# A change to a kernel

A Trainium2 kernel in Tile for eight cores. Each change is traced through the code before it is run; then its result is given, and at the end why.

## The inputs

From the reference program:

~~~python
kernel_name = 'mk_early_fusion_d1_tok_img1024_r4_10bf60'
~~~

The reference program's inputs, by name, type and shape, before any split over the cores:

~~~text
x: bfloat16 [32, 256, 64, 2]
txt: bfloat16 [32, 77, 256]
L0_tok_log_dt: bfloat16 [256]
L0_tok_inv_A_real: bfloat16 [256, 64]
L0_tok_A_imag: bfloat16 [256, 64]
L0_tok_B_ri: bfloat16 [256, 64, 2]
L0_attn_w_attn: bfloat16 [256, 768]
L0_attn_b_attn: bfloat16 [768]
L0_attn_w_proj: bfloat16 [256, 256]
L0_attn_b_proj: bfloat16 [256]
L0_ffn_ln_g: bfloat16 [256]
L0_ffn_ln_b: bfloat16 [256]
L0_ffn_bn_g: bfloat16 [256]
L0_ffn_bn_b: bfloat16 [256]
L0_ffn_bn_mean: bfloat16 [256]
L0_ffn_bn_var: bfloat16 [256]
L0_ffn_Wr: bfloat16 [256, 8]
L0_ffn_br: bfloat16 [8]
L0_ffn_W_down: bfloat16 [8, 256, 64]
L0_ffn_b_down: bfloat16 [8, 64]
L0_ffn_W_up: bfloat16 [8, 64, 256]
L0_ffn_b_up: bfloat16 [8, 256]
~~~

## The kernel

This version passes the check below.

~~~python
from contextlib import ExitStack
import concourse.bass as bass
from concourse import mybir
from concourse.libnrt import PhysicalAddress
from concourse.replica_groups import get_dma_mask_from_physical, logical_to_physical_core_id
ALU = mybir.AluOpType
AF = mybir.ActivationFunctionType
F32 = mybir.dt.float32
BF = mybir.dt.bfloat16
U32 = mybir.dt.uint32
I32 = mybir.dt.int32
ET = mybir.EngineType
PSUM = bass.MemoryType.PSUM
MESH = ("core_a", "core_b", "hbm")
GROUPS = [list(range(8))]
S = 333
SP = 384
NB = 4
CH = [(0, 128), (128, 128), (256, 77)]
PW = 666
LS = 2.0**-28
DMAX = 4e27
RMAX = 4e26
POFF = [0, 333, 538]
EPS = 1e-5
def input_shard_spec():
    return {
        "x": (None, MESH, None, None),
        "txt": (MESH, None, None),
        "L0_tok_log_dt": (MESH,),
        "L0_tok_inv_A_real": (MESH, None),
        "L0_tok_A_imag": (MESH, None),
        "L0_tok_B_ri": (MESH, None, None),
    }
def kernel(tc, ins, outs):
    nc = tc.nc
    V, G, A, T = nc.vector, nc.gpsimd, nc.scalar, nc.tensor
    out = outs[0]
    st = ExitStack()
    cp = st.enter_context(tc.tile_pool(name="const", bufs=1))
    wk = st.enter_context(tc.tile_pool(name="work", bufs=2))
    def ct(name, shape, dt=BF):
        return cp.tile(shape, dt, name=name)
    mm = T.matmul
    A.preload_act_table_set("natural_log_exp_and_others")
    eps1 = ct("eps1", [128, 1], F32)
    V.memset(eps1[:], EPS)
    eps2 = ct("eps2", [128, 1], F32)
    V.memset(eps2[:], EPS * EPS)
    P0 = ct("P0", [32, 257])
    xn = ct("xn", [128, 8, 128])
    xv = ins["x"][:, :, :, :].rearrange("c h n r -> (c h) (n r)").rearrange("(t p) f -> p t f", p=128)
    nc.sync.dma_start(out=P0[:, 0:64], in_=ins["L0_tok_inv_A_real"][:, :])
    nc.scalar.dma_start(out=P0[:, 256:257], in_=ins["L0_tok_log_dt"][:].unsqueeze(1))
    nc.sync.dma_start(out=P0[:, 64:128], in_=ins["L0_tok_A_imag"][:, :])
    nc.scalar.dma_start(out=P0[:, 128:256], in_=ins["L0_tok_B_ri"][:, :, :].rearrange("h n r -> h (n r)"))
    nc.sync.dma_start(out=xn[:, 0:4, :], in_=xv[:, 0:4, :])
    nc.scalar.dma_start(out=xn[:, 4:8, :], in_=xv[:, 4:8, :])
    wa = ct("wa", [128, 2, 768])
    nc.sync.dma_start(out=wa[:], in_=ins["L0_attn_w_attn"][:, :].rearrange("(k p) c -> p k c", p=128))
    txn = ct("txn", [77, NB, 256])
    nc.sync.dma_start(out=txn[:], in_=ins["txt"][:, :, :].rearrange("c s d -> s c d"))
    wp = ct("wp", [128, 2, 256])
    nc.sync.dma_start(out=wp[:], in_=ins["L0_attn_w_proj"][:, :].rearrange("(k p) c -> p k c", p=128))
    wd = ct("wd", [128, 2, 8, 64])
    for k in range(2):
        nc.sync.dma_start(out=wd[:, k], in_=ins["L0_ffn_W_down"][:, k * 128 : (k + 1) * 128, :].rearrange("e p h -> p e h"))
    wu = ct("wu", [65, 8, 256])
    nc.sync.dma_start(out=wu[0:64], in_=ins["L0_ffn_W_up"][:, :, :].rearrange("e h d -> h e d"))
    idf = ct("idf", [128, 128], F32)
    G.memset(idf[:], 1.0)
    G.affine_select(idf[:], idf[:], pattern=[[1, 128]], compare_op=ALU.is_equal, fill=0.0, base=0, channel_multiplier=-1)
    idb = ct("idb", [128, 128])
    G.tensor_copy(idb[:], idf[:])
    vecs = ["L0_attn_b_proj", "L0_ffn_ln_g", "L0_ffn_ln_b", "L0_ffn_bn_g", "L0_ffn_bn_b", "L0_ffn_bn_mean", "L0_ffn_bn_var"]
    vrow = ct("vrow", [20, 128])
    for i, n in enumerate(vecs):
        nc.gpsimd.dma_start(out=vrow[2 * i : 2 * i + 2, :], in_=ins[n][:].rearrange("(k p) -> k p", p=128))
    nc.gpsimd.dma_start(out=vrow[14:20, :], in_=ins["L0_attn_b_attn"][:].rearrange("(k p) -> k p", p=128))
    bdr = ct("bdr", [8, 64])
    nc.gpsimd.dma_start(out=bdr[:], in_=ins["L0_ffn_b_down"][:, :])
    wr = ct("wr", [128, 2, 8])
    nc.gpsimd.dma_start(out=wr[:], in_=ins["L0_ffn_Wr"][:, :].rearrange("(k p) e -> p k e", p=128))
    brb = ct("brb", [128, 8])
    nc.gpsimd.dma_start(out=brb[:], in_=ins["L0_ffn_br"][:].unsqueeze(0).to_broadcast([128, 8]))
    nc.gpsimd.dma_start(out=wu[64:65], in_=ins["L0_ffn_b_up"][:, :].unsqueeze(0))
    o256 = ct("o256", [128, 128])
    G.memset(o256[:], 1.0 / 256)
    cO = ct("cO", [128, 128])
    G.memset(cO[:], -1.0 / 256)
    cI = ct("cI", [128, 128])
    G.tensor_tensor(cI[:], idb[:], cO[:], op=ALU.add)
    o256f = ct("o256f", [128, 128], F32)
    G.memset(o256f[:], 1.0 / 256)
    ones1 = ct("ones1", [128, 1])
    G.memset(ones1[:], 1.0 / 256)
    onesp = ct("onesp", [128, 2, 32])
    G.memset(onesp[:], 0.0)
    G.memset(onesp[:, 0, 0:16], 1.0)
    G.memset(onesp[:, 1, 16:32], 1.0)
    iota8 = ct("iota8", [128, 8], F32)
    G.iota(iota8[:], pattern=[[1, 8]], base=0, channel_multiplier=0, allow_small_or_imprecise_dtypes=True)
    msk = ct("msk", [128, 2], F32)
    mrow = ct("mrow", [128, 8, 16], F32)
    G.memset(mrow[:], 0.0)
    G.memset(mrow[:, 0:8:2, :], 1.0)
    hT = ct("hT", [128, 2, NB, SP])
    G.memset(hT[:, :, :, S:SP], 0.0)
    PT = [ct(f"PT{i}", [128, 2, PW]) for i in range(6)]
    flg = ct("flg", [128, 3, 2 * NB], F32)
    bad = ct("bad", [128, 1], I32)
    xTs, kTs, h2s, hids = [], [], [], []
    for i in range(2):
        xTs.append(ct(f"xT{i}", [128, 2, SP]))
        G.memset(xTs[i][:, :, S:SP], 0.0)
        kTs.append(ct(f"kT{i}", [128, 2, 2, SP]))
        G.memset(kTs[i][:, :, :, S:SP], 0.0)
        h2s.append(ct(f"h2{i}", [128, 2, SP]))
        G.memset(h2s[i][:, :, S:SP], 0.0)
        hids.append(ct(f"hid{i}", [65, SP]))
        G.memset(hids[i][:, S:SP], 0.0)
    send = ct("send", [128, 8, 256])
    recv = ct("recv", [128, 8, 256])
    rgat = [ct(f"rgat{b}", [128, 8, 3, 256]) for b in range(NB)]
    ok = ct("ok", [128, 16], F32)
    G.memset(ok[:], 0.0)
    okall = ct("okall", [128, 8, 16], F32)
    idle = ct("idle", [128, 8, 16], F32)
    was = ct("was", [128, 2, 768])
    vT = ct("vT", [128, 20], F32)
    vTb = ct("vTb", [128, 20])
    bp2 = ct("bp2", [128, 2], F32)
    wds = ct("wds", [128, 2, 8, 65])
    G.memset(wds[:, :, :, 64:65], 0.0)
    gw = ct("gw", [128, 2, 512])
    bd2 = ct("bd2", [65, 8], F32)
    wrf = ct("wrf", [128, 2, 8], F32)
    brf = ct("brf", [128, 8], F32)
    def rsqrt(dst, v, n, tag, bias=None):
        t = wk.tile([128, n], F32, name="ln" + tag)
        if bias is None:
            A.activation(t[:], v, AF.Ln)
        else:
            A.activation(t[:], v, AF.Ln, bias=bias)
        A.activation(dst, t[:], AF.Exp, scale=-0.5)
    with tc.tile_pool(name="psA", bufs=1, space=PSUM) as pa, tc.tile_pool(name="wkA", bufs=1) as wa_pool:
        def at(name, shape, dt=F32):
            return wa_pool.tile(shape, dt, name=name)
        dt_ = at("dt_", [32, 1])
        A.activation(dt_[:], P0[:, 256:257], AF.Exp)
        eA = at("eA", [32, 64])
        A.activation(eA[:], P0[:, 0:64], AF.Exp)
        D = at("D", [32, 4, 64])
        m1 = at("m1", [32, 64])
        b2 = at("b2", [32, 64])
        t0 = at("t0", [32, 64])
        t1 = at("t1", [32, 64])
        V.tensor_scalar(b2[:], P0[:, 64:128], dt_[:], 0.5, op0=ALU.mult, op1=ALU.mult)
        V.tensor_tensor(t1[:], b2[:], b2[:], op=ALU.mult)
        V.tensor_scalar(m1[:], eA[:], dt_[:], 0.5, op0=ALU.mult, op1=ALU.mult)
        V.tensor_scalar(m1[:], m1[:], 1.0, None, op0=ALU.add)
        V.tensor_tensor(t0[:], m1[:], m1[:], op=ALU.mult)
        V.tensor_tensor(t0[:], t0[:], t1[:], op=ALU.add)
        V.reciprocal(t0[:], t0[:])
        V.scalar_tensor_tensor(D[:, 1], b2[:], -2.0, t0[:], op0=ALU.mult, op1=ALU.mult)
        V.tensor_tensor(t1[:], m1[:], t0[:], op=ALU.mult)
        V.tensor_scalar(D[:, 0], t1[:], 2.0, -1.0, op0=ALU.mult, op1=ALU.add)
        V.tensor_copy(D[:, 2:4], P0[:, 128:256].rearrange("p (n r) -> p r n", r=2))
        psD = pa.tile([128, 4, 16], F32, name="psD")
        for k in (2, 3, 0, 1):
            for hh in range(2):
                mm(psD[64 * hh : 64 * hh + 64, k, :], D[:, k, :], idf[0:32, 16 * hh : 16 * hh + 16], start=True, stop=True)
        X = at("X", [128, 3, 17, 16])
        V.memset(X[:, 1, 0, :], 1.0)
        V.memset(X[:, 0, 0, :], 0.0)
        V.memset(X[:, 2, 0, :], 0.0)
        V.tensor_copy(X[:, 1:3, 1, :], psD[:, 0:2, :])
        V.tensor_scalar(X[:, 0, 1, :], psD[:, 1, :], -1.0, None, op0=ALU.mult)
        BB = at("BB", [128, 2, 16])
        V.tensor_scalar(BB[:], psD[:, 2:4, :], 2.0, None, op0=ALU.mult)
        BL = at("BL", [128, 2, 2, 16], BF)
        V.tensor_copy(BL[:, 0], BB[:])
        u0 = at("u0", [128, 2, 16, 16])
        u1 = at("u1", [128, 2, 16, 16])
        def double(Z, base, m):
            a0, a1 = base, base + m
            r = Z[:, 1, a1 - 1, :].unsqueeze(1).unsqueeze(1).to_broadcast([128, 2, m, 16])
            i = Z[:, 2, a1 - 1, :].unsqueeze(1).unsqueeze(1).to_broadcast([128, 2, m, 16])
            V.tensor_tensor(u0[:, :, 0:m, :], Z[:, 1:3, a0:a1, :], r, op=ALU.mult)
            V.tensor_tensor(u1[:, :, 0:m, :], Z[:, 0:2, a0:a1, :], i, op=ALU.mult)
            V.tensor_tensor(Z[:, 1:3, a1 : a1 + m, :], u0[:, :, 0:m, :], u1[:, :, 0:m, :], op=ALU.add)
            V.tensor_scalar(Z[:, 0, a1 : a1 + m, :], Z[:, 2, a1 : a1 + m, :], -1.0, None, op0=ALU.mult)
        for m in (1, 2, 4, 8):
            double(X, 1, m)
        Q = at("Q", [128, 2, 3, 16, 8], BF)
        for g in range(2):
            A.activation(Q[:, g], X[:, :, 0:16, 8 * g : 8 * g + 8], AF.Copy)
        Y = at("Y", [128, 3, 8, 16])
        V.tensor_copy(Y[:, :, 0, :], X[:, :, 16, :])
        for m in (1, 2, 4):
            double(Y, 0, m)
        PB = at("PB", [128, 2, 2, 8, 8], BF)
        for g in range(2):
            V.tensor_copy(PB[:, g], Y[:, 1:3, :, 8 * g : 8 * g + 8])
        VT = [at(f"VT{g}", [128, 2, 8, 128], BF) for g in range(2)]
        tA = [at(f"tA{g}", [128, 7, 32, 8], BF) for g in range(2)]
        tB = [at(f"tB{g}", [128, 7, 32, 8], BF) for g in range(2)]
        def outer(E, g, a0, a1):
            n = a1 - a0
            q12 = Q[:, g, 1:3].rearrange("p r b h -> p (r b) h").unsqueeze(1).to_broadcast([128, n, 32, 8])
            q01 = Q[:, g, 0:2].rearrange("p r b h -> p (r b) h").unsqueeze(1).to_broadcast([128, n, 32, 8])
            pr = PB[:, g, 0, a0 - 1 : a1 - 1, :].unsqueeze(2).to_broadcast([128, n, 32, 8])
            pi = PB[:, g, 1, a0 - 1 : a1 - 1, :].unsqueeze(2).to_broadcast([128, n, 32, 8])
            sl = slice(a0 - 1, a1 - 1)
            E.tensor_tensor(tA[g][:, sl], q12, pr, op=ALU.mult)
            E.tensor_tensor(tB[g][:, sl], q01, pi, op=ALU.mult)
            tv = [t[:, sl].rearrange("p a (r b) h -> p a r (b h)", r=2) for t in (tA[g], tB[g])]
            E.tensor_tensor(VT[g][:, :, a0:a1].rearrange("p r a f -> p a r f"), tv[0], tv[1], op=ALU.add)
        psC = pa.tile([128, 2, 32, 16], F32, name="psC")
        for t in range(8):
            for ri in range(2):
                for hh in range(2):
                    lhs = xn[:, t, :].rearrange("p (n r) -> p r n", r=2)[:, ri, :]
                    rhs = idb[:].rearrange("p (c h) -> p c h", h=32)[:, :, 16 * hh : 16 * hh + 16]
                    mm(psC[64 * hh : 64 * hh + 64, ri, 4 * t : 4 * t + 4, :], lhs, rhs, start=True, stop=True)
        C3 = at("C3", [128, 3, 32, 16], BF)
        A.activation(C3[:, 1:3], psC[:], AF.Copy)
        A.activation(C3[:, 0], psC[:, 1], AF.Copy, scale=-1.0)
        GG = at("GG", [128, 2, 64, 16], BF)
        gA = at("gA", [128, 2, 64, 16], BF)
        gB = at("gB", [128, 2, 64, 16], BF)
        def gmul(E, lt, hs):
            n = hs.stop - hs.start
            br_ = BL[:, lt, 0, hs].unsqueeze(1).to_broadcast([128, 64, n])
            bi_ = BL[:, lt, 1, hs].unsqueeze(1).to_broadcast([128, 64, n])
            E.tensor_tensor(gA[:, lt, :, hs], C3[:, 1:3].rearrange("p r c h -> p (r c) h")[:, :, hs], br_, op=ALU.mult)
            E.tensor_tensor(gB[:, lt, :, hs], C3[:, 0:2].rearrange("p r c h -> p (r c) h")[:, :, hs], bi_, op=ALU.mult)
            E.tensor_tensor(GG[:, lt, :, hs], gA[:, lt, :, hs], gB[:, lt, :, hs], op=ALU.add)
        gmul(G, 0, slice(0, 16))
        w0 = at("w0", [128, 2, 16])
        w1 = at("w1", [128, 2, 16])
        V.tensor_tensor(w0[:], BB[:], Y[:, 1, 7, :].unsqueeze(1).to_broadcast([128, 2, 16]), op=ALU.mult)
        V.tensor_tensor(w1[:], BB[:], Y[:, 2, 7, :].unsqueeze(1).to_broadcast([128, 2, 16]), op=ALU.mult)
        V.tensor_tensor(BL[:, 1, 0], w0[:, 0], w1[:, 1], op=ALU.add)
        V.tensor_tensor(BL[:, 1, 1], w0[:, 1], w1[:, 0], op=ALU.subtract)
        for g in range(2):
            A.activation(VT[g][:, :, 0], Q[:, g, 1:3].rearrange("p r b h -> p r (b h)"), AF.Copy)
        def px(shape, dt=F32):
            return pa.tile(shape, dt, name="px", tag="px")
        psv = px([128, 20])
        mm(psv[:], vrow[:], idb[0:20, 0:20], start=True, stop=True)
        A.activation(vT[:], psv[:], AF.Copy)
        A.activation(vTb[:], psv[:], AF.Copy)
        psm = px([128, 1])
        mm(psm[:], mrow[:].rearrange("p a b -> p (a b)"), o256f[:, 0:1], start=True, stop=True)
        V.tensor_scalar(msk[:, 0:1], psm[:], 2.0, None, op0=ALU.mult)
        V.tensor_scalar(msk[:, 1:2], psm[:], -2.0, 1.0, op0=ALU.mult, op1=ALU.add)
        for k in range(2):
            for n in range(2):
                ps = px([128, 384])
                for kk in range(2):
                    mm(ps[:], (cI if k == kk else cO)[:], wa[:, kk, 384 * n : 384 * n + 384], start=(kk == 0), stop=(kk == 1))
                A.activation(was[:, k, 384 * n : 384 * n + 384], ps[:], AF.Copy)
        psX = px([128, 2, NB, 78], BF)
        for b in range(NB):
            for k in range(2):
                T.transpose(psX[:, k, b, 0:77], txn[:, b, 128 * k : 128 * k + 128], idb[0:77, 0:77])
        A.activation(hT[:, :, :, 256:S], psX[:, :, :, 0:77], AF.Copy)
        for k in range(2):
            A.activation(gw[:, k], wd[:, k].rearrange("p e h -> p (e h)"), AF.Copy, scale=vT[:, 2 + k : 3 + k])
        V1 = [ct(f"V1_{b}", [128, 3, 768]) for b in range(2)]
        for b in range(2):
            A.activation(V1[b][:], vT[:, 0:1].unsqueeze(1).to_broadcast([128, 3, 768]), AF.Copy, scale=0.0)
        outer(V, 0, 1, 8)
        gmul(V, 1, slice(0, 8))
        outer(G, 1, 5, 8)
        outer(V, 1, 1, 5)
        gmul(V, 1, slice(8, 16))
        psK = [[pa.tile([128, 8, 2, 32], F32, name=f"psK{g}{hh}") for hh in range(2)] for g in range(2)]
        for g in range(2):
            for h in range(8):
                for ri in range(2):
                    for hh in range(2):
                        ps = slice(64 * hh, 64 * hh + 64)
                        mm(
                            psK[g][hh][:, h],
                            VT[g][ps, ri].rearrange("p a (b h) -> p h (a b)", h=8)[:, h],
                            GG[ps, :, 32 * ri : 32 * ri + 32, 8 * g + h],
                            start=(ri == 0),
                            stop=(ri == 1),
                        )
            for hh in range(2):
                o = send[:].rearrange("p s f -> p (s f)").rearrange("p (dc l h) -> p dc l h", l=2, h=32)
                o = o[:, :, :, 16 * hh + 8 * g : 16 * hh + 8 * g + 8]
                i = psK[g][hh][:].rearrange("p h l c -> p c l h")
                if hh == 0:
                    A.activation(o, i, AF.Copy)
                else:
                    V.tensor_copy(o, i)
    cc = st.enter_context(tc.collective(replica_groups=GROUPS, shared_outs=[recv[:], okall[:], idle[:]] + [r[:] for r in rgat], sems=3 + 2 * NB))
    inc = cc.remote_dma_broadcast_einops(recv[:], send[:], remote_sem=cc.sems[0], rearrange="R p S f -> S p R f")
    cc.wait_inc(cc.sems[0], inc, acquire=[recv[:]])
    sc = st.enter_context(tc.tile_pool(name="sc", bufs=2, space=PSUM))
    pv = st.enter_context(tc.tile_pool(name="pv", bufs=1, space=PSUM))
    mp = st.enter_context(tc.tile_pool(name="mp", bufs=2, space=PSUM))
    def mtile(shape, dt=F32):
        return mp.tile(shape, dt, name="mt", tag="mt")
    def square(src, tag, eng=V):
        sq = wk.tile([128, 2, SP], BF, name="sq" + tag)
        eng.tensor_tensor(sq[:], src, src, op=ALU.mult)
        return sq
    def stats(pairs, tag, second):
        nb = len(pairs)
        n = 3 * nb
        ps = mtile([128, 2, n])
        for i, (t, q) in enumerate(pairs):
            for j in range(3):
                for w, x in ((0, t), (1, q)):
                    for k in range(2):
                        mm(ps[:, w, 3 * i + j : 3 * i + j + 1], x[:, k, 128 * j : 128 * j + 128], ones1[:], start=(k == 0), stop=(k == 1))
        sm = wk.tile([128, 2, n], F32, name="sm" + tag)
        V.tensor_copy(sm[:], ps[:])
        v = wk.tile([128, n], F32, name="va" + tag)
        V.tensor_tensor(v[:], sm[:, 0], sm[:, 0], op=ALU.mult)
        V.tensor_tensor(v[:], sm[:, 1], v[:], op=ALU.subtract)
        rb = wk.tile([128, n], BF, name="rb" + tag)
        if second:
            V.tensor_scalar(v[:], v[:], 0.0, 1.0 + EPS, op0=ALU.max, op1=ALU.mult)
        else:
            V.tensor_scalar(v[:], v[:], 0.0, None, op0=ALU.max)
        return rb, lambda: rsqrt(rb[:], v[:], n, tag, bias=eps2[:] if second else eps1[:])
    def spread(rb, i):
        R = mtile([128, S])
        for j, (s0, w) in enumerate(CH):
            mm(R[:, s0 : s0 + w], rb[:, 3 * i + j : 3 * i + j + 1].to_broadcast([128, 128]), idb[:, 0:w], start=True, stop=True)
        return R
    def unpack(b):
        V.tensor_copy(
            hT[:, :, b, 0:256].rearrange("p l (r h) -> p l r h", h=32),
            recv[:].rearrange("p r (c l h) -> p c l r h", c=NB, l=2)[:, b],
        )
    qTs = {}
    rbs = {}
    prepared = []
    def late_prep():
        for k in range(2):
            ps = mtile([128, 512])
            for kk in range(2):
                mm(ps[:], (cI if k == kk else cO)[:], gw[:, kk], start=(kk == 0), stop=(kk == 1))
            A.activation(wds[:, k, :, 0:64], ps[:].rearrange("p (e h) -> p e h", h=64), AF.Copy)
        yield 2
        psb = mtile([128, 2])
        for m in range(2):
            for k in range(2):
                mm(psb[:, m : m + 1], wp[:, k, 128 * m : 128 * m + 128], vTb[:, 18 + k : 19 + k], start=(k == 0), stop=(k == 1))
        V.tensor_tensor(bp2[:], psb[:], vT[:, 0:2], op=ALU.add)
        yield 2
        psbd = mtile([64, 8])
        mm(psbd[:], bdr[:], idb[0:8, 0:8], start=True, stop=False, skip_group_check=True)
        for e in range(8):
            for k in range(2):
                mm(psbd[:, e : e + 1], wd[:, k, e, :], vTb[:, 4 + k : 5 + k], start=False, stop=(e == 7 and k == 1), skip_group_check=True)
        V.memset(bd2[64:65, :], 1.0)
        V.tensor_copy(bd2[0:64, :], psbd[:])
        yield 2
        bns = wk.tile([128, 2], F32, name="bns")
        V.tensor_scalar(bns[:], vT[:, 12:14], EPS, None, op0=ALU.add)
        rsqrt(bns[:], bns[:], 2, "bn")
        V.tensor_tensor(bns[:], bns[:], vT[:, 6:8], op=ALU.mult)
        yield 2
        cv = wk.tile([128, 2], F32, name="cv")
        V.tensor_tensor(cv[:], vT[:, 4:6], vT[:, 10:12], op=ALU.subtract)
        V.tensor_tensor(cv[:], cv[:], bns[:], op=ALU.mult)
        V.tensor_tensor(cv[:], cv[:], vT[:, 8:10], op=ALU.add)
        yield 2
        gbn = wk.tile([128, 2], F32, name="gbn")
        V.tensor_tensor(gbn[:], bns[:], vT[:, 2:4], op=ALU.mult)
        wr32 = wk.tile([128, 2, 8], F32, name="wr32")
        V.tensor_copy(wr32[:], wr[:])
        gwr = wk.tile([128, 2, 8], F32, name="gwr")
        for k in range(2):
            V.tensor_scalar(gwr[:, k], wr32[:, k], gbn[:, k : k + 1], None, op0=ALU.mult)
        yield 2
        psr = mtile([128, 16])
        for k in range(2):
            mm(psr[:, 0:8], o256f[:], gwr[:, k], start=(k == 0), stop=(k == 1))
        for k in range(2):
            V.tensor_tensor(wrf[:, k], gwr[:, k], psr[:, 0:8], op=ALU.subtract)
        V.tensor_scalar(wrf[:], wrf[:], 1.0 / S, None, op0=ALU.mult)
        yield 2
        psr2 = mtile([128, 8])
        for k in range(2):
            mm(psr2[:], cv[:, k : k + 1].to_broadcast([128, 128]), wr32[:, k], start=(k == 0), stop=(k == 1))
        V.tensor_tensor(brf[:], psr2[:], brb[:], op=ALU.add)
        yield 2
        prepared.append(True)
    def stats_rest():
        sqs = []
        for b in range(1, NB):
            sqs.append((hT[:, :, b, :], square(hT[:, :, b, :], str(b), G)[:]))
            yield 1
        yield 2
        rb, root = stats(sqs, "r", False)
        root()
        yield 4
        for b in range(1, NB):
            rbs[b] = (rb, b - 1)
    def pre(b):
        h = hT[:, :, b, :]
        xT, kT, v1 = xTs[b % 2], kTs[b % 2], V1[b % 2]
        R = spread(*rbs[b])
        V.tensor_tensor(xT[:, :, 0:S], h[:, :, 0:S], R[:].unsqueeze(1).to_broadcast([128, 2, S]), op=ALU.mult)
        qT = wk.tile([128, 2, S], BF, name="qT")
        kf = wk.tile([128, 2, S], BF, name="kf")
        qTs[b] = qT
        yield 3
        for m in (0, 2, 1, 3):
            ps = mtile([128, S])
            for k in range(2):
                mm(ps[:], was[:, k, 128 * m : 128 * m + 128], xT[:, k, 0:S], start=(k == 0), stop=(k == 1))
            bias = vT[:, 14 + m : 15 + m]
            if m < 2:
                V.tensor_scalar(qT[:, m], ps[:], bias, None, op0=ALU.add)
            else:
                V.tensor_scalar(kf[:, m - 2], ps[:], bias, None, op0=ALU.add)
                for par in range(2):
                    V.tensor_scalar(kT[:, m - 2, par, 0:S], kf[:, m - 2], msk[:, par : par + 1], None, op0=ALU.mult)
            yield 1
        for j in range(3):
            ps = mtile([128, 256])
            for k in range(2):
                mm(ps[:], xT[:, k, 128 * j : 128 * j + 128], was[:, k, 512:768], start=(k == 0), stop=(k == 1))
            V.tensor_copy(
                v1[:, j].rearrange("p (g t c) -> p g t c", t=2, c=48)[:, :, :, 0:16],
                ps[:].rearrange("p (g t d) -> p g t d", t=2, d=16),
            )
            yield 1
    def pt(b, u):
        return PT[(8 * b + u) % 6]
    def operands(b, u):
        half = u // 4
        qT, kT = qTs[b], kTs[b % 2]
        hp = (0, 4, 1, 5)[u % 4]
        ops = []
        for hd in (hp, hp + 2):
            rs = slice(32 * (hd // 2), 32 * (hd // 2) + 32)
            ops.append((kT[rs, half, hd % 2, :], qT[rs, half, :], (32 * (hd // 2), 0)))
        return ops
    sss = {}
    def scores(t):
        b, u, part = t // 16, t % 16 // 2, t % 2
        ops = operands(b, u)
        ss = sss[t] = sc.tile([128, 2, 512], F32, name="ss", tag="sc")
        if part == 0:
            for i, (kk, qq, tp) in enumerate(ops):
                mm(ss[:, i, 0:S], kk[:, 0:128], qq, start=True, stop=True, tile_position=tp)
            return
        for i, (kk, qq, tp) in enumerate(ops):
            mm(ss[:, i, 0:205], kk[:, 128:256], qq[:, 128:S], start=True, stop=True, tile_position=tp)
        for i, (kk, qq, tp) in enumerate(ops):
            mm(ss[:, i, 205:282], kk[:, 256:384], qq[:, 256:S], start=True, stop=True, tile_position=tp)
    def exps(t):
        b, u, part = t // 16, t % 16 // 2, t % 2
        P, ss = pt(b, u), sss.pop(t)
        if part == 0:
            A.activation(P[:, :, 0:S], ss[:, :, 0:S], AF.Exp, scale=0.25)
            return
        A.activation(P[:, :, S : S + 282], ss[:, :, 0:282], AF.Exp, scale=0.25)
        blk = P[:].rearrange("p i (c w) -> p i c w", c=2)[:, :, :, 0:128]
        G.affine_select(blk, blk, pattern=[[0, 2], [0, 2], [1, 128]], compare_op=ALU.is_ge, fill=0.0, base=0, channel_multiplier=-1)
        blk = P[0:77, :, 538:615]
        G.affine_select(blk, blk, pattern=[[0, 2], [1, 77]], compare_op=ALU.is_ge, fill=0.0, base=0, channel_multiplier=-1)
    pvs = {}
    order = [0]
    aTs = {}
    def weigh(b, half, par, chunks):
        v1 = V1[b % 2]
        for c in chunks:
            s0, w = CH[c]
            for nd in "ND":
                for g in range(4):
                    P = pt(b, 4 * half + 2 * par + g // 2)[0:w, g % 2, POFF[c] : POFF[c] + S - s0]
                    o = 96 * (4 * half + g) + 32 * par
                    mm(
                        pvs[nd][32 * g : 32 * g + 32, s0:S],
                        v1[0:w, c, o : o + 32] if nd == "N" else onesp[0:w, par],
                        P,
                        start=(par == 0 and c == 0),
                        stop=(par == 1 and c == 2),
                        tile_position=(0, 32 * g),
                        skip_group_check=True,
                    )
    def close(b, half, par):
        yield 3
        i = 2 * b + half
        while order[0] < 2 * i + par:
            yield -1
        if par == 0:
            pvs["N"] = pv.tile([128, S], F32, name="pvN")
            pvs["D"] = pv.tile([128, S], F32, name="pvD")
        weigh(b, half, par, (0, 1, 2))
        if par == 0:
            order[0] += 1
            return
        if half == 0:
            aTs[b] = wk.tile([128, 2, S], BF, name="aT")
        ln_ = wk.tile([128, S], F32, name="lnD")
        V.tensor_scalar(ln_[:], pvs["D"][:], DMAX, None, op0=ALU.min, op1=ALU.max, accum_out=flg[:, 0, i : i + 1])
        yield 4
        A.activation(ln_[:], ln_[:], AF.Ln, scale=LS)
        rec = wk.tile([128, S], F32, name="rec")
        A.activation(rec[:], ln_[:], AF.Exp, scale=-1.0, accum_out=flg[:, 1, i : i + 1])
        yield 2
        V.scalar_tensor_tensor(
            aTs[b][:, half], pvs["N"][:], LS, rec[:], op0=ALU.mult, op1=ALU.mult, accum_out=flg[:, 2, i : i + 1]
        )
        order[0] += 1
        if half == 1:
            add(finish(b), 1 if b == NB - 1 else 2)
            if b == NB - 1:
                add(share_flags(), 2)
    def share_flags():
        yield 3
        good = wk.tile([128, 3, 2 * NB], F32, name="good")
        V.tensor_tensor(good[:, 2], flg[:, 2], flg[:, 2], op=ALU.mult)
        V.tensor_scalar(good[:, 0], flg[:, 0], 0.9 * DMAX, None, op0=ALU.is_lt)
        V.tensor_scalar(good[:, 1], flg[:, 1], RMAX, None, op0=ALU.is_lt)
        V.tensor_scalar(good[:, 2], good[:, 2], 1e37, None, op0=ALU.is_lt)
        gsum = wk.tile([128, 1], F32, name="gsum")
        V.tensor_reduce(gsum[:], good[:], axis=mybir.AxisListType.XY, op=ALU.add)
        yield 3
        ps = mtile([128, 1])
        mm(ps[:], o256f[:], gsum[:], start=True, stop=True)
        V.tensor_copy(ok[:, 0:1], ps[:])
        inc = cc.remote_dma_broadcast_einops(okall[:], ok[:], remote_sem=cc.sems[1 + 2 * NB], repeat="R p f -> S p R f")
        cc.wait_inc(cc.sems[1 + 2 * NB], inc, acquire=[okall[:]])
        yield 8
        tot = wk.tile([128, 1], F32, name="tot")
        V.tensor_reduce(tot[:], okall[:].rearrange("p r f -> p (r f)"), axis=mybir.AxisListType.X, op=ALU.add)
        V.tensor_scalar(bad[:], tot[:], 8.0 * 6 * NB * 128 / 256 - 0.25, None, op0=ALU.is_lt)
    def attend(b):
        qT, kT, v1 = qTs[b], kTs[b % 2], V1[b % 2]
        aT = aTs[b] = wk.tile([128, 2, S], BF, name="aT")
        for half in range(2):
            pn = pv.tile([128, S], F32, name="pvN")
            for hd in range(8):
                g, par = hd // 2, hd % 2
                rs = slice(32 * g, 32 * g + 32)
                for j, (s0, w) in enumerate(CH):
                    ps = mtile([128, S])
                    mm(ps[0:w, :], qT[rs, half, s0 : s0 + w], kT[rs, half, par, 0:S], start=True, stop=True, tile_position=(32 * g, 0))
                    sx = wk.tile([128, S], F32, name="lnD")
                    V.tensor_copy(sx[0:w], ps[0:w])
                    G.affine_select(sx[0:w], sx[0:w], pattern=[[-1, S]], compare_op=ALU.is_ge, fill=-40000.0, base=s0, channel_multiplier=1)
                    mx = wk.tile([128, 1], F32, name="nm")
                    V.tensor_reduce(mx[0:w], sx[0:w], axis=mybir.AxisListType.X, op=ALU.max)
                    V.tensor_scalar(mx[0:w], mx[0:w], -0.25, None, op0=ALU.mult)
                    den = wk.tile([128, 1], F32, name="gs")
                    pr = wk.tile([128, S], F32, name="rec")
                    A.activation(pr[0:w], sx[0:w], AF.Exp, scale=0.25, bias=mx[0:w], accum_out=den[0:w])
                    V.reciprocal(den[0:w], den[0:w])
                    pb = wk.tile([128, 2, S], BF, name="kf")
                    V.tensor_scalar(pb[0:w, 0], pr[0:w], den[0:w], None, op0=ALU.mult)
                    for c, (t0_, kw) in enumerate(CH):
                        pt_ = mtile([128, 128], BF)
                        T.transpose(pt_[0:kw, 0:w], pb[0:w, 0, t0_ : t0_ + kw], idb[0:w, 0:w])
                        V.tensor_copy(PT[c][0:kw, 0, s0 : s0 + w], pt_[0:kw, 0:w])
                for c, (_, kw) in enumerate(CH):
                    o = 96 * (4 * half + g) + 32 * par
                    mm(
                        pn[32 * g : 32 * g + 32, :],
                        v1[0:kw, c, o : o + 32],
                        PT[c][0:kw, 0, 0:S],
                        start=(par == 0 and c == 0),
                        stop=(par == 1 and c == 2),
                        tile_position=(0, 32 * g),
                        skip_group_check=True,
                    )
            V.tensor_copy(aT[:, half], pn[:])
    def finish(b):
        yield 3
        while not prepared:
            yield -1
        yield from ffn(b, rgat)
        yield 2
        gather(b, rgat, 1)
    def ffn(b, bufs):
        h, h2, hid, aT = hT[:, :, b, :], h2s[b % 2], hids[b % 2], aTs[b]
        for m in range(2):
            ps = mtile([128, S])
            for k in range(2):
                mm(ps[:], wp[:, k, 128 * m : 128 * m + 128], aT[:, k, :], start=(k == 0), stop=(k == 1))
            V.scalar_tensor_tensor(h2[:, m, 0:S], ps[:], bp2[:, m : m + 1], h[:, m, 0:S], op0=ALU.add, op1=ALU.add)
            yield 1
        sq = square(h2[:], "2")
        yield 2
        rb, root = stats([(h2[:], sq[:])], "2", True)
        yield 4
        root()
        yield 3
        R2 = spread(rb, 0)
        hr = wk.tile([128, 2, S], BF, name="hr")
        xs = wk.tile([128, 2], F32, name="xs")
        for k in range(2):
            V.scalar_tensor_tensor(hr[:, k], h2[:, k, 0:S], 1.0, R2[:], op0=ALU.mult, op1=ALU.mult, accum_out=xs[:, k : k + 1])
        yield 3
        psl = mtile([128, 8])
        for k in range(2):
            mm(psl[:], xs[:, k : k + 1].to_broadcast([128, 128]), wrf[:, k], start=(k == 0), stop=(k == 1))
        lg = wk.tile([128, 8], F32, name="lg")
        V.tensor_tensor(lg[:], psl[:], brf[:], op=ALU.add)
        mx = wk.tile([128, 8], F32, name="mx")
        ix = wk.tile([128, 8], U32, name="ix")
        V.max(mx[:], lg[:])
        V.max_index(ix[:], mx[:], lg[:])
        nm = wk.tile([128, 1], F32, name="nm")
        V.tensor_scalar(nm[:], mx[:, 0:1], -1.0, None, op0=ALU.mult)
        ixf = wk.tile([128, 1], F32, name="ixf")
        V.tensor_copy(ixf[:], ix[:, 0:1])
        yield 4
        ex = wk.tile([128, 8], F32, name="ex")
        gs = wk.tile([128, 1], F32, name="gs")
        A.activation(ex[:], lg[:], AF.Exp, bias=nm[:], accum_out=gs[:])
        yield 1
        gate = wk.tile([128, 1], F32, name="gate")
        V.reciprocal(gate[:], gs[:])
        oh = wk.tile([65, 8], F32, name="oh")
        V.tensor_scalar(oh[:], iota8[0:65, :], ixf[0:65, :], gate[0:65, :], op0=ALU.is_equal, op1=ALU.mult)
        gb = wk.tile([65, 1], F32, name="gb")
        ohx = wk.tile([65, 8], F32, name="ohx")
        V.scalar_tensor_tensor(ohx[:], oh[:], 1.0, bd2[:], op0=ALU.mult, op1=ALU.mult, accum_out=gb[:])
        e_ = nc.values_load(ix[0:1, 0:1], engines=[ET.PE], min_val=0, max_val=7)
        psh = mtile([65, S])
        wdf = wds[:].rearrange("p k e h -> p k (e h)")
        for k in range(2):
            mm(psh[:], wdf[:, k, bass.ds(e_ * 65, 65)], hr[:, k, :], start=(k == 0), stop=(k == 1))
        yield 1
        A.activation(hid[:, 0:S], psh[:], AF.Relu, bias=gb[:], scale=gate[0:65, :])
        yield 2
        wuf = wu[:].rearrange("p e d -> p (e d)")
        for j in range(3):
            pso = mtile([128, 256])
            js = slice(128 * j, 128 * j + 128)
            for k in range(2):
                mm(pso[:, 128 * k : 128 * k + 128], h2[:, k, js], idb[:], start=(k == 0), stop=False, skip_group_check=True)
            mm(pso[:], hid[:, js], wuf[:, bass.ds(e_ * 256, 256)], start=False, stop=True, skip_group_check=True)
            V.tensor_copy(bufs[b][:, 0, j], pso[:])
            yield 1
    def gather(b, bufs, first):
        sem = cc.sems[first + b]
        g = bufs[b]
        for arm in tc.SwitchCoreId([ET.Pool, ET.SP]):
            rank = arm.logical % 8
            base = arm.logical - rank
            tgt = logical_to_physical_core_id(base, arm.node_id_4)
            tp = PhysicalAddress.from_phys(tgt, node_id=arm.node_id_4)
            if rank != 0:
                mask = get_dma_mask_from_physical(arm.pa.phys, tgt)
                cc.remote_dma(
                    g[:, rank].rearrange("p j d -> p (j d)"),
                    g[:, 0].rearrange("p j d -> p (j d)"),
                    remote_sem=sem,
                    pid=tp.pnc,
                    routing_id=tp.rid,
                    dma_engine_mask=mask,
                )
            else:
                tot = 0
                for r in range(1, 8):
                    src = logical_to_physical_core_id(base + r, arm.node_id_4)
                    tot += bin(get_dma_mask_from_physical(src, tgt)).count("1")
                cc.wait_inc(sem, tot, acquire=[g[:, 1:8]])
                ov = out[:, :, :].rearrange("(r c) s d -> c s r d", c=NB)[b]
                for j, (s0, w) in enumerate(CH):
                    nc.sync.dma_start(out=ov[s0 : s0 + w], in_=g[0:w, :, j, :])
    for b in range(NB):
        unpack(b)
    slot = 0
    fill = []
    def add(g, prio=0):
        fill.append([slot + next(g), g, prio])
    def step(g):
        d = next(g[1], None)
        if d is None:
            fill.remove(g)
        else:
            g[0] = slot + abs(d)
        return d is None or d > 0
    def advance(limit=99):
        for g in sorted(fill, key=lambda g: g[2]):
            if g[0] <= slot and limit:
                limit -= step(g)
    def pre_next(b):
        while b not in rbs:
            yield -1
        yield from pre(b)
    nxt = [None] * (NB + 1)
    with tc.manual_schedule(engines={ET.PE}):
        warm = pv.tile([128, 512], F32, name="pvN")
        def busy(n):
            for _ in range(n):
                mm(warm[:], o256[:], wa[:, 0, 0:512], start=True, stop=True)
        busy(8)
        rb0, root = stats([(hT[:, :, 0, :], square(hT[:, :, 0, :], "0")[:])], "0", False)
        root()
        rbs[0] = (rb0, 0)
        nxt[0] = [0, pre(0), -1]
        fill.append(nxt[0])
        busy(4)
        for n in (2, 1, 0):
            step(nxt[0])
            busy(n)
        scores(0)
        scores(1)
        exps(0)
        exps(1)
        for _ in stats_rest():
            pass
        add(late_prep(), 3)
        for v in range(8 * NB):
            b, u = v // 8, v % 8
            if u == 7 and b + 1 < NB:
                while nxt[b + 1] in fill:
                    slot += 1
                    advance()
            if v:
                exps(2 * v)
                exps(2 * v + 1)
            if v + 1 < 8 * NB:
                scores(2 * v + 2)
                scores(2 * v + 3)
            if u % 2 == 1:
                add(close(b, u // 4, (u % 4) // 2))
            if u == (1 if b else 0) and b + 1 < NB:
                nxt[b + 1] = [slot, pre_next(b + 1), 1]
                fill.append(nxt[b + 1])
            advance(2)
            slot += 1
            advance(2)
            slot += 1
        while fill:
            advance()
            slot += 1
    redo = nc.values_load(bad[0:1, 0:1], min_val=0, max_val=1)
    with tc.If(redo != 0):
        for b in range(NB):
            for j in range(3):
                V.memset(rgat[b][0:1, 1, j, 0:1], 0.0)
                V.tensor_copy(ok[0:1, 1 + 3 * b + j : 2 + 3 * b + j], rgat[b][0:1, 1, j, 0:1])
        inc = cc.remote_dma_broadcast_einops(idle[:], ok[:], remote_sem=cc.sems[2 + 2 * NB], repeat="R p f -> S p R f")
        cc.wait_inc(cc.sems[2 + 2 * NB], inc, acquire=[idle[:]])
        zero = wk.tile([1, 1], F32, name="zero")
        V.tensor_scalar(zero[:], idle[0:1, 7, 1:2], 0.0, None, op0=ALU.mult)
        f0, root = stats([(hT[:, :, 0, :], square(hT[:, :, 0, :], "0")[:])], "0", False)
        root()
        f1, root = stats([(hT[:, :, b, :], square(hT[:, :, b, :], str(b))[:]) for b in range(1, NB)], "r", False)
        root()
        for b in range(NB):
            rbs[b] = (f1, b - 1) if b else (f0, 0)
            for _ in pre(b):
                pass
            attend(b)
            for _ in ffn(b, rgat):
                pass
            V.tensor_tensor(rgat[b][0:1, 0, 0, 0:1], rgat[b][0:1, 0, 0, 0:1], zero[:], op=ALU.add)
            gather(b, rgat, 1 + NB)
    st.close()
~~~

## The check

Each version is built for the chip and then run in the instruction-level simulator with its race detector on. The run must end, and the outputs must be finite and agree with the reference within bounds. A version can fail by a data race, a semaphore race, a deadlock, NaN or inf, wrong values, a read of memory that it has not written, or a refusal by the build. The simulator fills memory that was never written with NaN and refuses most reads of bytes that still belong to an earlier tile. Tile gives a tile its slot at its first write; tiles of one tag take their slots in the order in which the code first writes them, while other ready work may be reordered; a deadlock over slots is found when the kernel is built.

## Change 1, to the kernel above

~~~diff
--- before.py
+++ after.py
@@ -459,6 +459,9 @@
             mm(ss[:, i, 0:205], kk[:, 128:256], qq[:, 128:S], start=True, stop=True, tile_position=tp)
         for i, (kk, qq, tp) in enumerate(ops):
             mm(ss[:, i, 205:282], kk[:, 256:384], qq[:, 256:S], start=True, stop=True, tile_position=tp)
+    def stir(n):
+        for _ in range(n):
+            mm(pvs["D"][:, 336:512], o256[:], was[:, 0, 0:176], start=True, stop=True, skip_group_check=True)
     def exps(t):
         b, u, part = t // 16, t % 16 // 2, t % 2
         P, ss = pt(b, u), sss.pop(t)
@@ -497,7 +500,7 @@
             yield -1
         if par == 0:
             pvs["N"] = pv.tile([128, S], F32, name="pvN")
-            pvs["D"] = pv.tile([128, S], F32, name="pvD")
+            pvs["D"] = pv.tile([128, 512], F32, name="pvD")
         weigh(b, half, par, (0, 1, 2))
         if par == 0:
             order[0] += 1
@@ -505,7 +508,7 @@
         if half == 0:
             aTs[b] = wk.tile([128, 2, S], BF, name="aT")
         ln_ = wk.tile([128, S], F32, name="lnD")
-        V.tensor_scalar(ln_[:], pvs["D"][:], DMAX, None, op0=ALU.min, op1=ALU.max, accum_out=flg[:, 0, i : i + 1])
+        V.tensor_scalar(ln_[:], pvs["D"][:, 0:S], DMAX, None, op0=ALU.min, op1=ALU.max, accum_out=flg[:, 0, i : i + 1])
         yield 4
         A.activation(ln_[:], ln_[:], AF.Ln, scale=LS)
         rec = wk.tile([128, S], F32, name="rec")
@@ -696,7 +699,7 @@
         yield from pre(b)
     nxt = [None] * (NB + 1)
     with tc.manual_schedule(engines={ET.PE}):
-        warm = pv.tile([128, 512], F32, name="pvN")
+        warm = pvs["D"] = pv.tile([128, 512], F32, name="pvD")
         def busy(n):
             for _ in range(n):
                 mm(warm[:], o256[:], wa[:, 0, 0:512], start=True, stop=True)
@@ -728,6 +731,7 @@
                 exps(2 * v + 1)
             if v + 1 < 8 * NB:
                 scores(2 * v + 2)
+                stir(5 if b == 0 else 4)
                 scores(2 * v + 3)
             if u % 2 == 1:
                 add(close(b, u // 4, (u % 4) // 2))
@@ -738,8 +742,11 @@
             slot += 1
             advance(2)
             slot += 1
+        end = sc.tile([128, 2, 512], F32, name="ss", tag="sc")
         while fill:
             advance()
+            for i in range(1):
+                mm(end[:, i % 2, :], o256[:], wa[:, 0, 0:512], start=True, stop=True)
             slot += 1
     redo = nc.values_load(bad[0:1, 0:1], min_val=0, max_val=1)
     with tc.If(redo != 0):
~~~

### Trace

1. The hunks, in the diff's order.
- New `stir(n)`: n matmuls into `pvs["D"][:, 336:512]` (PSUM), stationary `o256`, moving `was[:, 0, 0:176]`, each `start=True, stop=True, skip_group_check=True`.
- `close`: the `pvD` tile grows from [128, 333] to [128, 512] F32.
- `close`: the clamp read becomes `pvs["D"][:, 0:S]`.
- `warm` moves from tag `pvN` to `pvD`, and is also bound to `pvs["D"]`.
- Main loop: `stir(5 if b == 0 else 4)` between `scores(2 * v + 2)` and `scores(2 * v + 3)`.
- Tail: `end`, a tile of tag `sc`, takes one 512-column matmul per pass of `while fill`.

2. Space. Is there a bank for the larger tile? `sc` has two slots of [128, 2, 512] F32, 4 KiB each, which is 4 banks. `mp` has 2 banks. `pv` has `pvN` (1332 bytes, padded to a bank) and `pvD` (2048 bytes, exactly a bank). The total is 8 of 8, as before, because 1332 bytes was already padded. `end` uses an existing tag of the same shape. This closes.

3. Operands of `stir`. The output has 512 - 336 = 176 columns and the moving slice has 176. `o256` is [128, 128] BF and `was` is [128, 2, 768] BF, so K = 128 and M = 128. The output is fp32 and ends at byte 2048 of its bank. `was` is written by `A.activation(was[:, k, 384 * n : ...], ps[:], AF.Copy)` for both k and n, under that name, before any `stir`. Legal and initialized.

4. Does `pvs["D"]` exist at the first `stir`? At v = 0 no `close` has run, but `warm = pvs["D"] = pv.tile(...)` precedes the loop, and `busy(8)` has written it. The stirs of v = 0, 1 and 2 go to `warm`. A new `pvD` tile comes at the first `close` with par 0. With one slot, it must wait until the last access of `warm`; that is the stir of v = 2, earlier in PE program order. PE is under `manual_schedule`, so there is no slot cycle here.

5. `end`. Its first write follows `scores(63)` in program order, and the slots are freed by `exps` calls that were issued at v = 31. At v = 31 the guard `v + 1 < 8 * NB` is false, so neither scores nor stir run. `end` is only written by PE and nothing reads it; its index `i % 2` is 0. It is written at least once, since closes are still pending after v = 31. Nothing waits on a later event. This closes.

6. The read by VectorE. `V.tensor_scalar(ln_[:], pvs["D"][:, 0:S], ...)` reads columns 0 to 332 while later stirs write 336 to 511 of the same tile. The bytes are disjoint, but the bank is shared, and the Trainium skill says that a PE write and a VectorE read in one bank and quadrant collide even at different columns. Tile serializes same-bank pairs of two engines within a tensor, so the next stir waits for the read. No collision follows.

7. Written bits. `weigh` accumulates into `pvs["D"]` over two calls: `start=(par == 0 and c == 0)` and `stop=(par == 1 and c == 2)`. Can a stir fall between the par 0 call and the par 1 call? The slots by hand:
- v = 1, slot 2: `add(close(0, 0, 0))`; its `yield 3` makes it due at slot 5.
- v = 2: advances at slots 4 and 5. At slot 5 `close` is first in the priority sort (prio 0), `order[0]` is 0, the new `pvN` and `pvD` are made, and `weigh(0, 0, 0, ...)` is issued. `order[0]` becomes 1.
- v = 3, slot 6: `scores(8)`, `stir(5)`, `scores(9)`, then `add(close(0, 0, 1))`, due at slot 9.
- v = 4, slot 8: `scores(10)`, `stir(5)`, `scores(11)`; the advance at slot 9 issues `weigh(0, 0, 1, ...)`.
Ten stir matmuls with `start=True` therefore stand between the halves, on the very tile that holds the open sum. PE order is the written order, and matmuls complete in program order, so this holds on every schedule.

8. What does such a stir do to columns 0 to 332? By the Trainium skill's PSUM page, a first-flag matmul clears the written bits, not the data, over the whole 2 KiB bank times every quadrant it writes. M = 128 covers all four quadrants. Afterwards bits are set only for columns 336 to 511. The kernel itself leans on this width: in `ffn`, `mm(pso[:, 128 * k : ...], ..., start=(k == 0), stop=False)` writes columns 128 to 255 without start and relies on the k = 0 start having cleared them. So the separation of columns does not protect the sum. `skip_group_check=True` on both sides means that the group check is skipped.

9. Effect on D. In `weigh(0, 0, 1)`, chunk 0 writes `pvs["D"][32g : 32g+32, 0:333]` with start false. All those bits are clear, so it overwrites. The stationary operand is `onesp[:, 1]`, which is 1 only in columns 16 to 31 and 0 in columns 0 to 15. Output rows 32g to 32g+15, which held the denominators of the par 0 heads, become exactly 0. Chunks 1 and 2 then add 0 to them. Rows 16 to 31 come out right. `pvN` is another bank, which no stir touches, so the numerators survive.

10. Downstream. The clamp `min(DMAX)` leaves 0. `A.activation(ln_[:], ln_[:], AF.Ln, scale=LS)` takes the log of 0, which is minus infinity. `AF.Exp` with `scale=-1.0` gives plus infinity in `rec`, and its accumulator goes to infinity in `flg[:, 1, 0]`. `aTs[0]` gets N × LS × inf, infinite wherever N is nonzero. The projection sums infinities of mixed sign over `wp`, so `h2` takes NaN and the first-pass `ffn` works on it.

11. A middle and a last trip. For half 1 of b = 0, par 0 is queued at u = 5 and par 1 at u = 7, again with stirs between. For b = 3, half 1, u = 5 is v = 29, due inside v = 30; par 1 is queued at v = 31. The stir at v = 30 comes before that par 0 weigh, and v = 31 has none. That last half may be clean, but the first is not.

12. Does the fallback hide it? `good[:, 1]` fails for an infinite sum, so `bad` would be set and the `tc.If(redo != 0)` block would recompute with `attend`, which does not use `pvD`. That could mend the final output, but the infinity and NaN have already occurred on the way, and the router's `V.max_index` and `values_load` ran on NaN. What index comes of NaN is not shown.

13. Weighing. Space, initialization, slots and bank access close. The certain fault is the clearing of the open denominator sum by `stir`'s `start=True`, met first at v = 3. It should surface as log of zero, then inf and NaN. A finite wrong result or a bad expert index is less likely, and a rescue through the redo block is a small remaining chance of passing.

Verdict before the run: it produces NaN or inf (chance of passing: 5 in 100).

### Result

The version produced NaN or inf.

~~~text
concourse.bass_interp.WorkerFailure: Worker process crashed during simulation: 1 (exit code 1), 2 (exit code 1), 3 (exit code 1), 4 (exit code 1), 5 (exit code 1), 6 (exit code 1), 7 (exit code 1), 8 (exit code 1)
Worker 1 raised bass_rust.NonfiniteError: dt.float32@lnD_841_set:[[333, 128], [1, 333]]_acted has 21312 nonfinite elements, 50%
(The other workers' errors are in this exception's `raised`, and on stderr.)
~~~

## Trying a fix

Steps 7 to 9 hold. The 21312 nonfinite elements of `lnD` are 64 partitions times 333 columns: 16 zeroed rows in each of four quadrants. A repair must keep `stir` from clearing written bits; `start=False` does so and leaves clearing to `weigh`.

~~~diff
--- before.py
+++ after.py
@@ -462,5 +462,5 @@
     def stir(n):
         for _ in range(n):
-            mm(pvs["D"][:, 336:512], o256[:], was[:, 0, 0:176], start=True, stop=True, skip_group_check=True)
+            mm(pvs["D"][:, 336:512], o256[:], was[:, 0, 0:176], start=False, stop=True, skip_group_check=True)
     def exps(t):
         b, u, part = t // 16, t % 16 // 2, t % 2
~~~

Bits of columns 0 to 332 now survive between the two `weigh` calls. Early stirs add onto `warm`, which `busy` wrote; after each new `pvD`, `weigh` has cleared the bank, so the first stir overwrites, as `pso` already does for k = 1. Repeated sums of finite weights stay finite and unread. Banks and slots stay unchanged. The remaining risk is a refusal of the unstarted columns or a fault hidden behind the early stop. Chance of passing: 88 in 100.

The patched version passed the check.

The run confirms that with `start=False` the open sum survives and that the build and simulator accept unstarted columns 336 to 511; the patched version was not run on a chip. The patch cures the fault, adds no order and gives up no stir or tail matmul. "Steps 7 to 9 hold" is too wide: at slot 5 `nxt[0]`, with prio -1, sorts before `close`, which still issues its `weigh` there.

## Why change 1 failed

The deciding rule is on the Trainium skill's PSUM page: a first-flag matmul clears the written bits, though not the data, over the whole 2 KiB bank in every quadrant it writes. Before the change, no matmul went into the `pvD` bank between the two `weigh` calls of a group.

By that page silicon would lose these denominators too. If `rec` becomes infinite there as step 10 expects, `good[:, 1]` sets `bad` and the `redo` block recomputes with `attend` (not run). On a chip that recovery stands behind the first pass; whether it would mend the outputs is not shown.

The trace in hindsight. The verdict was right. Steps 8 and 9 decided it, with the count of ten stirs in step 7. One clause of step 7 is false: at slot 5 `close` is not first in the priority sort, because `nxt[0]` (prio -1) still has a step of `pre(0)` due there. `advance(2)` allows two steps, so `close` still issues its `weigh` at slot 5 and the rest of the step stands. Step 10's infinite `rec` and NaN in `h2` were not reached, since the run stopped at the Ln output. That settles step 12's doubt for the simulator: the redo block had no chance to act. What index `V.max_index` gives on NaN remains open. The patched version passed with the bank, the slots and the tail matmuls of steps 2 to 6 unchanged.

To carry over. When matmuls are inserted into spare columns of a PSUM bank that holds an open accumulation, check their start flag against the whole bank and every quadrant written, and walk the issue order between the group's first and last matmul.
